# A change to a kernel

A Trainium2 kernel in raw Bass. Each change is traced through the code before it is run; then its result is given, and at the end why.

## The inputs

The reference program's inputs, by name, type and shape:

~~~text
L0_attn_x: float32 [1, 2048, 128]
L0_attn_Wq: float32 [128, 128]
L0_attn_bq: float32 [128]
L0_attn_Wk: float32 [128, 128]
L0_attn_bk: float32 [128]
L0_attn_Wv: float32 [128, 128]
L0_attn_bv: float32 [128]
L0_attn_q_conv: float32 [128, 4]
L0_attn_k_conv: float32 [128, 4]
L0_attn_v_conv: float32 [128, 4]
L0_attn_Wa: float32 [128, 16]
L0_attn_ba: float32 [16]
L0_attn_Wb: float32 [128, 16]
L0_attn_bb: float32 [16]
L0_attn_Wg: float32 [128, 128]
L0_attn_bg: float32 [128]
L0_attn_gn_scale: float32 [128]
L0_attn_gn_bias: float32 [128]
L0_attn_Wo: float32 [128, 128]
L0_attn_bo: float32 [128]
L0_ffn_Wr1: float32 [128, 64]
L0_ffn_br1: float32 [64]
L0_ffn_ln_scale: float32 [64]
L0_ffn_ln_bias: float32 [64]
L0_ffn_Wr2: float32 [64, 8]
L0_ffn_br2: float32 [8]
L0_ffn_W1: float32 [8, 128, 1024]
L0_ffn_b1: float32 [8, 1024]
L0_ffn_W2: float32 [8, 512, 128]
L0_ffn_b2: float32 [8, 128]
L1_attn_ln1_scale: float32 [128]
L1_attn_ln1_bias: float32 [128]
L1_attn_Wq: float32 [128, 16, 8]
L1_attn_bq: float32 [16, 8]
L1_attn_Wk: float32 [128, 16, 8]
L1_attn_bk: float32 [16, 8]
L1_attn_Wv: float32 [128, 16, 8]
L1_attn_bv: float32 [16, 8]
L1_attn_Wo: float32 [16, 8, 128]
L1_attn_bo: float32 [128]
L1_attn_ln2_scale: float32 [128]
L1_attn_ln2_bias: float32 [128]
L1_attn_W1: float32 [128, 512]
L1_attn_b1: float32 [512]
L1_attn_W2: float32 [512, 128]
L1_attn_b2: float32 [128]
L1_ffn_Win: float32 [128, 64]
L1_ffn_bin_: float32 [64]
L1_ffn_W1: float32 [64, 16]
L1_ffn_b1: float32 [64, 16]
L1_ffn_W2: float32 [64, 16]
L1_ffn_b2: float32 [64]
L1_ffn_Wout: float32 [64, 128]
L1_ffn_bout: float32 [128]
L2_attn_wq: float32 [128, 128]
L2_attn_wk: float32 [128, 128]
L2_attn_wv: float32 [128, 128]
L2_attn_wgq: float32 [128, 64]
L2_attn_wgk: float32 [128, 64]
L2_attn_wgv: float32 [128, 64]
L2_attn_r_out_w: float32 [64, 128]
L2_attn_gate_local_w: float32 [16, 8]
L2_attn_gate_remote_w: float32 [16, 8]
L2_attn_w_out: float32 [128, 128]
L2_ffn_W_r: float32 [128, 128]
L2_ffn_W_k: float32 [128, 128]
L2_ffn_W_v: float32 [128, 128]
L2_ffn_mu_r: float32 [128]
L2_ffn_mu_k: float32 [128]
L3_attn_Wq: float32 [128, 1024]
L3_attn_Wkv: float32 [128, 2048]
L3_attn_Wo: float32 [1024, 128]
L3_attn_bo: float32 [128]
L3_ffn_attn_nw: float32 [128]
L3_ffn_attn_nb: float32 [128]
L3_ffn_wg: float32 [128, 8]
L3_ffn_inter_w: float32 [8, 128, 512]
L3_ffn_inter_b: float32 [8, 512]
L3_ffn_output_w: float32 [8, 512, 128]
L3_ffn_output_b: float32 [8, 128]
L3_ffn_res_inter_w: float32 [128, 512]
L3_ffn_res_inter_b: float32 [512]
L3_ffn_res_output_w: float32 [512, 128]
L3_ffn_res_output_b: float32 [128]
L3_ffn_res_coef: float32 [128, 2]
~~~

## The kernel

This version passes the check below. Parts that the changes do not touch are left out, as marked.

~~~python
import math
from contextlib import ExitStack, contextmanager
import concourse.bass as bass
from concourse import mybir
F32 = mybir.dt.float32
ALU = mybir.AluOpType
ACT = mybir.ActivationFunctionType
AX = mybir.AxisListType
ds = bass.ds
P = 128
TOK = 2048
CH = 512
NCH = TOK // CH
NT = TOK // P
# ... lines 15 to 22 left out
def cs(c):
    return slice(c * CH, (c + 1) * CH)
@contextmanager
def stage(nc, *signals):
    sems = [nc.alloc_semaphore(f"{name}_{nc.next_id()}") for name in signals]
    with nc.Block() as block:
        yield (block, *sems)
    nc.clear_and_free_semaphores(sems)
    nc.all_engine_barrier()
# ... lines 32 to 44 left out
    at, n = {}, 0
# ... lines 46 to 48 left out
        at[name] = n
# ... lines 50 to 52 left out
    at, tiles = row_of_vectors()
    m.at = at
    m.ident = alloc("ident", [P, P])
# ... lines 56 to 94 left out
            def load(eng, names):
                for name in names:
                    tile, r = divmod(at[name], P)
                    src = inp[name]
                    if len(src.shape) == 2:
                        src = src.rearrange("a b -> (a b)")
                    w = SHORT.get(name, P)
                    eng.dma_start(rows[r:r + VECTORS[name], tile, 0:w], src.rearrange("(r c) -> r c", c=w))\
                       .then_inc(rows_loaded, 16)
# ... lines 104 to 132 left out
        ps = own.enter_context(psum(nc, "x_turned", [P, NCH, CH]))
# ... lines 134 to 147 left out
        ps = own.enter_context(psum(nc, "y_turned", [P, NCH, CH]))
# ... lines 149 to 167 left out
def layernorm(nc, m, src, dst, eps, width=P, scale=None, bias=None, after=None, loads=()):
# ... lines 169 to 237 left out
    sb = lambda name, shape: own.enter_context(sbuf(nc, name, shape))
# ... lines 239 to 248 left out
def l0_project(nc, m, r, w):
    with ExitStack() as own:
        sb = lambda name, shape: own.enter_context(sbuf(nc, name, shape))
# ... lines 252 to 255 left out
        ps = own.enter_context(psum(nc, "proj", [P, 2, 4, CH]))
# ... lines 257 to 259 left out
        QKV = ((r.q, "L0_attn_bq"), (r.k, "L0_attn_bk"), (r.bv, "L0_attn_bv"))
# ... lines 261 to 374 left out
        sb = lambda name, shape: own.enter_context(sbuf(nc, name, shape))
# ... lines 376 to 448 left out
        sb = lambda name, shape: own.enter_context(sbuf(nc, name, shape))
# ... lines 450 to 453 left out
        ps = own.enter_context(psum(nc, "group_sums", [P, CH]))
# ... lines 455 to 494 left out
EXPERTS = 8
FF = 512
FT = FF // P
# ... lines 498 to 501 left out
        sb = lambda name, shape: own.enter_context(sbuf(nc, name, shape))
# ... lines 503 to 579 left out
def expert_sum(nc, m, src, w1, w2, halves, b1, b2, wT, scan=None):
    HT = halves * FT
    with ExitStack() as own:
        sb = lambda name, shape: own.enter_context(sbuf(nc, name, shape))
# ... lines 584 to 590 left out
        part = sb("weighted", [P, 2, CH])
# ... lines 592 to 794 left out
        sb = lambda name, shape: own.enter_context(sbuf(nc, name, shape))
# ... lines 796 to 815 left out
        sb = lambda name, shape: own.enter_context(sbuf(nc, name, shape))
# ... lines 817 to 842 left out
        sb = lambda name, shape: own.enter_context(sbuf(nc, name, shape))
# ... lines 844 to 905 left out
def hidden_mlp(nc, m, src, wa, wb, b1, b2, base):
    with ExitStack() as own:
        hid = own.enter_context(sbuf(nc, "mlp_hidden", [P, 2, FT, CH]))
        ups, yps = own.enter_context(psum(nc, "mlp_up", [P, 4, CH])), own.enter_context(psum(nc, "mlp_down", [P, 2, CH]))
        with stage(nc, "up", "hidden", "down", "based", "added") as (block, up, hidden, down, based, added):
            @block.tensor
            def _(pe):
                for c in range(NCH):
# ... lines 914 to 919 left out
                    for f in range(FT):
                        pe.wait_ge(hidden, c * FT + f + 1)
                        mm = pe.matmul(yps[:, c % 2, :], wb[:, f, :], hid[:, c % 2, f, :], start=(f == 0), stop=(f == FT - 1))
# ... lines 923 to 943 left out
def layer1_attention(nc, m, inp):
    KEPS = 1e-3
    with ExitStack() as own:
        sb = lambda name, shape: own.enter_context(sbuf(nc, name, shape))
        y, q, xres = sb("l1_y", [P, TOK]), sb("phi_q", [P, TOK]), sb("x_res", [P, TOK])
        wq, wkv, wo, bkv = sb("w_q", [P, P]), sb("w_kv", [P, 2 * P]), sb("w_o", [P, P]), sb("b_kv", [1, 2 * P])
# ... lines 950 to 1016 left out
        with ExitStack() as inner:
            num = inner.enter_context(psum(nc, "numerator", [P, 2, CH]))
            den = inner.enter_context(psum(nc, "denominator", [P, 2, CH]))
            ops = inner.enter_context(psum(nc, "attn_proj", [P, 2, CH]))
            with stage(nc, "num_ready", "den_ready", "logged", "inverted", "attn_ready", "projected", "res_ready", "res_biased") as (
                    block, num_ready, den_ready, logged, inverted, attn_ready, projected, res_ready, res_biased):
                @block.tensor
                def _(pe):
                    def project(c):
                        pe.wait_ge(attn_ready, c + 1)
                        if c >= 2:
                            pe.wait_ge(res_ready, c - 1)
                        pe.matmul(ops[:, c % 2, :], wo[:], q[:, cs(c)], start=True, stop=True).then_inc(projected, 1)
# ... lines 1030 to 1068 left out
        sb = lambda name, shape: own.enter_context(sbuf(nc, name, shape))
# ... lines 1070 to 1151 left out
        sb = lambda name, shape: own.enter_context(sbuf(nc, name, shape))
# ... lines 1153 to 1159 left out
        ps = own.enter_context(psum(nc, "rk", [P, 4, CH]))
# ... lines 1161 to 1218 left out
WIN = 32
LAT, LH = 64, 8
NEG = -1e30
def l2_window(nc, m, inp, r):
    STEPS = TOK // (2 * WIN)
    KW = 2 * WIN
    with ExitStack() as own:
        sb = lambda name, shape: own.enter_context(sbuf(nc, name, shape))
# ... lines 1227 to 1231 left out
        wv = sb("w_v", [P, P])
# ... lines 1233 to 1242 left out
        tps = own.enter_context(psum(nc, "window_turned", [P, 2, CH]))
        ops = own.enter_context(psum(nc, "window_out", [P, 2, CH]))
        with stage(nc, "padded", "k_cut", "masks_set", "vmask_set", "q_masked", "x_copied", "v_raw", "scored",
# ... lines 1246 to 1258 left out
            def before(s, n):
                return isinstance(s, int) and s < n
            def at(t, s, off):
                return t[:, s * KW + off:s * KW + off + KW] if isinstance(s, int) else t[:, ds(s * KW + off, KW)]
            G8 = [P, 8, KW]
            @block.gpsimd
            def _(pool):
# ... lines 1266 to 1270 left out
                for q in range(4):
                    part = mask[q * WIN:(q + 1) * WIN, :]
# ... lines 1273 to 1275 left out
                for q in range(4):
                    part = mask[q * WIN:(q + 1) * WIN, :]
# ... lines 1278 to 1307 left out
            def _(pe):
                pe.wait_ge(k_cut, 4)
                pe.wait_ge(padded, 3)
                def front(s, par):
# ... lines 1312 to 1316 left out
                    for b in range(2):
                        mm = pe.matmul(vps[:, par, b * P:(b + 1) * P], xw[:, par, b].rearrange("p a j -> p (a j)"), wv[:],
                                       start=True, stop=True)
                    mm.then_inc(v_raw, 1)
                    for b in range(2):
                        keys = kg[:, :, (s * 2 + b) * WIN:(s * 2 + b + 2) * WIN] if isinstance(s, int) \
                            else kg[:, :, ds(s * KW + b * WIN, KW)]
                        mm = pe.matmul(sps[:, par, b * 256:(b + 1) * 256], qm[:, par, b].rearrange("p a i -> p (a i)"), keys,
                                       start=True, stop=True)
                    mm.then_inc(scored, 1)
                def back(s, k):
# ... lines 1328 to 1332 left out
                    for i in range(4):
                        mm = pe.transpose(tps[:, par, i * P:(i + 1) * P],
# ... lines 1335 to 1338 left out
                    for b in range(2):
                        for i in range(2):
                            mm = pe.matmul(ops[:, par, b * P:(b + 1) * P], vm[:, k, b, i, :], pt[:, par, 2 * b + i, :],
# ... lines 1342 to 1351 left out
            def _(act):
                def exp(s, k):
                    act.wait_ge(less_max, s + 1)
                    act.activation(x[:, k], x[:, k], ACT.Exp).then_inc(exped, 1)
                exp(0, 0)
                def body(s, k):
# ... lines 1358 to 1363 left out
                    act.activation(pt[:, par].rearrange("p a n -> p (a n)"), tps[:, par, :], ACT.Copy).then_inc(pt_ready, 1)
                steps(act, body)
            @block.vector
            def _(dve):
                for g in range(4):
                    dve.tensor_scalar(kg[:, g, WIN:], r.k[:], m.hdiv[:, g:g + 1], None, ALU.mult).then_inc(k_cut, 1)
                for i in range(2):
                    for pair in range(2):
# ... lines 1372 to 1374 left out
                        dve.wait_ge(vmask_set, 2 * (2 * i + pair) + 1)
                        dve.memset(vmask[i * 64:(i + 1) * 64, pair, 32 * g:32 * g + 32], 1.0).then_inc(vmask_set, 1)
                dve.wait_ge(vmask_set, 8)
                dve.wait_ge(masks_set, 12)
                def front(s, k):
# ... lines 1380 to 1383 left out
                    dve.wait_ge(v_raw, s + 1)
# ... lines 1385 to 1387 left out
                    dve.wait_ge(scored, s + 1)
# ... lines 1389 to 1401 left out
                def middle(s, k):
                    dve.wait_ge(exped, s + 1)
# ... lines 1404 to 1427 left out
def l2_latent(nc, m, inp, r):
# ... lines 1429 to 1431 left out
    with ExitStack() as own:
        sb = lambda name, shape: own.enter_context(sbuf(nc, name, shape))
# ... lines 1434 to 1447 left out
        tps = own.enter_context(psum(nc, "latent_turned", [P, 2, CH]))
        rps = own.enter_context(psum(nc, "latent_out", [LD, 2, CH]))
        with stage(nc, "mask_set", "pooled", "kv_raw", "blocks", "q_raw", "q_ready", "scored", "shifted", "maxed",
# ... lines 1451 to 1463 left out
            def before(n, k):
                return isinstance(n, int) and n < k
            def ahead(n, k=2):
# ... lines 1467 to 1470 left out
            def _(pool):
                pool.memset(lmask[:], 0.0).then_inc(mask_set, 1)
                pool.wait_ge(mask_set, 1)
                for q in range(4):
                    part = lmask[q * 32:(q + 1) * 32]
# ... lines 1476 to 1483 left out
            def _(pe):
# ... lines 1485 to 1489 left out
                def project(n):
                    if not before(n, 1):
                        pe.wait_ge(q_ready, n)
                    pe.matmul(qps[0:LD, 0:P], wg[:, 0, :], tile(m.xn, n), start=True, stop=True).then_inc(q_raw, 1)
                def score(n, par):
# ... lines 1495 to 1497 left out
                    pe.matmul(sps[:, par, :], gq[:, par, :], gk[:].rearrange("p h n -> p (h n)"), start=True, stop=True)\
                      .then_inc(scored, 1)
                def body(n, k):
# ... lines 1501 to 1509 left out
                    for i in range(4):
                        mm = pe.transpose(tps[:, par, i * P:(i + 1) * P],
                                          x[:, k, 2 * i:2 * i + 2, :].rearrange("p g j -> p (g j)"), m.ident[:])
                    mm.then_inc(turned, 1)
                    pe.wait_ge(pt_ready, n + 1)
                    for i in range(4):
                        mm = pe.matmul(rps[:, par, 0:P], gv[:, i, :], pt[:, par, i, :], start=(i == 0), stop=(i == 3))
                    mm.then_inc(out_raw, 1)
# ... lines 1518 to 1523 left out
            def _(act):
                def copy_q(n, par):
                    act.wait_ge(q_raw, n + 1)
                    if not before(n, 2):
                        act.wait_ge(scored, n - 1)
                    act.activation(gq[:, par, :], qps[0:LD, 0:P], ACT.Copy).then_inc(q_ready, 1)
                def exp(n, k):
                    act.wait_ge(less_max, n + 1)
                    act.activation(x[:, k], x[:, k], ACT.Exp).then_inc(exped, 1)
                def body(n, k):
# ... lines 1534 to 1541 left out
                    act.activation(pt[:, par].rearrange("p a n -> p (a n)"), tps[:, par, :], ACT.Copy).then_inc(pt_ready, 1)
# ... lines 1543 to 1548 left out
            def _(dve):
                CHUNK = TOK // NL
                dve.tensor_reduce(pm[:], m.xn[:].rearrange("p (n c) -> p n c", c=CHUNK), AX.X, ALU.add).then_inc(pooled, 1)
# ... lines 1552 to 1554 left out
                dve.tensor_copy(pool2[:], pm[:].unsqueeze(1).to_broadcast([P, 2, NL])).then_inc(pooled, 1)
                dve.wait_ge(kv_raw, 1)
                dve.tensor_tensor(gk[:], cps[0:LD, 0:NL].unsqueeze(1).to_broadcast([LD, LH, NL]),
                                  m.head_ones[0:LD, 0:LD].rearrange("p (h e) -> p h e", e=HD)[:, :, 0:1]
                                  .to_broadcast([LD, LH, NL]), ALU.mult).then_inc(blocks, 1)
# ... lines 1560 to 1569 left out
                def front(n, k):
# ... lines 1571 to 1574 left out
                    dve.wait_ge(scored, n + 1)
# ... lines 1576 to 1580 left out
                def middle(n, k):
                    dve.wait_ge(exped, n + 1)
# ... lines 1583 to 1601 left out
def layer2_attention(nc, m, inp):
    with ExitStack() as own:
        sb = lambda name, shape: own.enter_context(sbuf(nc, name, shape))
# ... lines 1605 to 1611 left out
        with ExitStack() as inner:
            r.k = inner.enter_context(sbuf(nc, "l2_k", [P, TOK]))
            with psum(nc, "qk_proj", [P, 2, NCH, CH]) as ps, stage(nc, "q_raw", "k_raw", "q_ready", "k_ready", "gates") as (
                    block, q_raw, k_raw, q_ready, k_ready, gates):
                @block.tensor
                def _(pe):
                    for c in range(NCH):
                        pe.matmul(ps[:, 0, c, :], w[:, 0, :], m.xn[:, cs(c)], start=True, stop=True).then_inc(q_raw, 1)
                        pe.matmul(ps[:, 1, c, :], w[:, 1, :], m.xn[:, cs(c)], start=True, stop=True).then_inc(k_raw, 1)
                @block.scalar
                def _(act):
                    for c in range(NCH):
                        act.wait_ge(q_raw, c + 1)
                        act.activation(r.q[:, cs(c)], ps[:, 0, c, :], ACT.Copy).then_inc(q_ready, 1)
                @block.vector
                def _(dve):
                    for i, name in enumerate(("L2_attn_gate_local_w", "L2_attn_gate_remote_w")):
                        dve.tensor_scalar(gate_w[:, i, :], m.head_ones[:], m.col(name), None, ALU.mult).then_inc(gates, 1)
                    for c in range(NCH):
                        dve.wait_ge(k_raw, c + 1)
# ... lines 1632 to 1638 left out
        with stage(nc, "logits", "gated", "rem_raw", "local_scaled", "rem_scaled", "mixed", "projected", "added") as (
                block, logits, gated, rem_raw, local_scaled, rem_scaled, mixed, projected, added):
            @block.tensor
            def _(pe):
                def project(c):
                    pe.wait_ge(mixed, c + 1)
                    if c >= 2:
                        pe.wait_ge(added, c - 1)
                    pe.matmul(ops[:, c % 2, :], w[:, 2, :], r.local[:, cs(c)], start=True, stop=True).then_inc(projected, 1)
# ... lines 1648 to 1682 left out
F16 = mybir.dt.float16
# ... lines 1684 to 1686 left out
        while i < len(a) and i * len(b) <= (j + early) * len(a):
            out.append(a[i])
            i += 1
        out.append(y)
    return out + a[i:]
def layer3_attention(nc, m, inp):
    H, DH = 16, 64
    SCALE, EPS = DH ** -0.5, 1e-8
    LIFT = 2.0 ** 14
    VW = 2 * DH + 1
    PAIRS = NT // 2
    LAG = 2
# ... lines 1699 to 1706 stand in the diff
    for p in range(2, NT + 2):
        for half in (1, 0):
            slot_of[p, half] = len(slots)
            slots.append((p, half))
    assert len(slots) % RING == 0
    for p in range(2):
        for half in (1, 0):
            slot_of[p, half] = slot_of[NT + p, half] - len(slots)
    def banks(p, half):
        s = slot_of[p, half] % RING
        return slice(2 * s, 2 * s + 2)
    exps_of = lambda p: (1, 0) if ORDER[p] >= NT // 2 else (0,)
    exps_before = lambda p: sum(len(exps_of(x)) for x in range(p))
    NEXP = exps_before(NT)
    exps_by = lambda p, half: exps_before(p) + exps_of(p).index(half) + 1
    def place(p):
        t = ORDER[p]
        return p // 2 % 2, (0 if p % 2 == 0 else ORDER[p - 1] + 1), t + 1
    held_by = lambda p: (p - 4, p - 3) if p in (0, 2) else (p - 4,)
    def wait(eng, sem, value):
        if not isinstance(value, int) or value > 0:
            eng.wait_ge(sem, value)
    def heads(eng, prologue, head, epilogue):
        prologue(lambda per_head, k, ahead=0: per_head * (ahead - 1) + k)
# ... lines 1731 to 1737 stand in the diff
        pair(H // 2 - 1, False, True)
        epilogue(lambda per_head, k, ahead=0: H * per_head + ahead * per_head + k)
    def heads_in_line(prologue, head, epilogue):
        prologue(lambda per_head, k, ahead=0: per_head * (ahead - 1) + k)
        for h in range(H):
            head(lambda per_head, k, ahead=0: (h + ahead) * per_head + k, h % 2, h, h == 0, h == H - 1)
        epilogue(lambda per_head, k, ahead=0: H * per_head + ahead * per_head + k)
    def shift(at, par, p, n=NT):
        d = p // n
# ... lines 1747 to 1756 stand in the diff
            ph, pl = sb("p_high", [P, 2, BLOCKS, P], F16), sb("p_low", [P, 2, BLOCKS, P], F16)
            pTh, pTl = sb("pT_high", [P, 2, BLOCKS, P], F16), sb("pT_low", [P, 2, BLOCKS, P], F16)
            tri = sb("past", [P, P])
            mx, bias = sb("half_max", [P, 2, 2]), sb("exp_bias", [P, NT])
            raw = sb("o_raw", [P, 2, NT, VW])
            den = sb("den", [P, 2, 2, NT])
# ... lines 1763 to 1774 stand in the diff
                PER_SLOT = NT // 4
                def turned_before(eng, turned, at, p):
                    for before in held_by(p):
                        now, _, b = shift(at, 0, before)
                        wait(eng, turned[b % 4], now(16 * PER_SLOT, turns_by(b)))
                @block.sync
                def _(sp):
# ... lines 1782 to 1789 stand in the diff
                        wait(sp, summed, at(PAIRS, p // 2 + 1 - 2))
                        sp.dma_start_transpose(pTh[:, buf, b0:b0 + n, :], flat(ph[:, buf, b0:b0 + n, :]))\
                          .then_inc(high_turned[p % 4], 16)
                    def turn_low(at, p):
                        buf, b0, n = place(p)
                        wait(sp, p_low, at(NT, p + 1))
# ... lines 1796 to 1818 stand in the diff
                        part = lambda a: raw[:, par, n, a:a + DH]
# ... lines 1820 to 1827 stand in the diff
                        wait(pool, exped, at(NEXP, exps_before(p + 1)))
                        diag = p32[:, buf, b0 + n - 1, :]
                        pool.tensor_tensor(diag, diag, tri[:], ALU.mult).then_inc(masked, 1)
                    def low(at, p):
                        buf, b0, n = place(p)
                        wait(pool, p_high, at(NT, p + 1))
                        turned_before(pool, low_turned, at, p)
                        pool.tensor_tensor(flat(pl[:, buf, b0:b0 + n, :]), flat(p32[:, buf, b0:b0 + n, :]),
                                           flat(ph[:, buf, b0:b0 + n, :]), ALU.subtract).then_inc(p_low, 1)
                    def prologue(at):
                        pool.memset(tri[:], 1.0).then_inc(const_set, 1)
                        pool.memset(v2[:, :, :, 2 * DH:VW], 1.0).then_inc(const_set, 1)
                        pool.wait_ge(const_set, 2)
# ... lines 1841 to 1858 stand in the diff
                    def free(at, p, half, first):
                        slot, ahead = slot_of[p, half] - RING, 0
                        if slot < 0:
                            slot, ahead = slot + len(slots), -1
                        if slots[slot] is None:
                            slot -= RING
                            if slot < 0:
                                slot, ahead = slot + len(slots), ahead - 1
                        p, half = slots[slot]
                        if first and ahead and p < NT:
                            return
                        now, _, p = shift(at, 0, p)
                        wait(pe, half_maxed, now(2 * NT, 2 * p + 2 - half, ahead))
# ... lines 1872 to 1902 stand in the diff
                                mm = pe.matmul(ps[:, b.start + i, :], q, k[:, par, cs(2 * half + i)], start=start, stop=not start)
                        mm.then_inc(scored, 1)
                    def products(pair):
                        return [(p, part, b) for p in (2 * pair, 2 * pair + 1) for part in range(2) for b in range(ORDER[p] + 1)]
                    def add_up(at, par, pair, piece, pieces):
                        work = products(pair)
                        mine = work[piece * len(work) // pieces:(piece + 1) * len(work) // pieces]
                        for p, part, b in mine:
                            buf, b0, n = place(p)
                            if b == 0:
                                wait(pe, (high_turned, low_turned)[part][p % 4], at(16 * PER_SLOT, turns_by(p)))
# ... lines 1914 to 1944 stand in the diff
                                    free(shift(at, 0, NT)[0], p, half, False)
                                scores(at, 1, NT + p, half)
                    def epilogue(at):
                        for pair in range(-LAG, 0):
                            now, v_par, k = shift(at, 0, pair, PAIRS)
                            add_up(now, v_par, k, 0, 1)
                    heads(pe, prologue, head, epilogue)
                @block.scalar
                def _(act):
# ... lines 1954 to 1968 stand in the diff
                        wait(act, p_low, at(NT, held_by(p)[-1] + 1))
                        for half in exps_of(p):
                            first, w = 8 * half, min(n - 8 * half, 8)
                            act.activation(flat(p32[:, buf, b0 + first:b0 + first + w, :]),
                                           flat(ps[:, banks(p, half), :])[:, 0:w * P], ACT.Exp,
                                           bias=bias[:, p:p + 1]).then_inc(exped, 1)
                    def split(at, p):
                        buf, b0, n = place(p)
                        wait(act, masked, at(NT, p + 1))
                        turned_before(act, high_turned, at, p)
                        act.activation(flat(ph[:, buf, b0:b0 + n, :]), flat(p32[:, buf, b0:b0 + n, :]), ACT.Copy)\
                           .then_inc(p_high, 1)
                    def out(at, par, pair):
                        wait(act, summed, at(PAIRS, pair + 1))
# ... lines 1983 to 1989 stand in the diff
                                out(*shift(at, par, s - LAG - 1, PAIRS))
# ... lines 1991 to 2003 stand in the diff
                            out(*shift(at, 0, pair, PAIRS))
                    heads(act, prologue, head, epilogue)
                @block.vector
                def _(dve):
# ... lines 2008 to 2026 stand in the diff
                        for half in (1, 0):
                            wait(dve, scored, now(2 * NT, 2 * p + 2 - half))
                            dve.tensor_reduce(mx[:, p % 2, half:half + 1], flat(ps[:, b[half], :]), AX.X, ALU.max, negate=True)\
                               .then_inc(half_maxed, 1)
                        wait(dve, half_maxed, now(2 * NT, 2 * p + 2))
                        wait(dve, exped, now(NEXP, exps_before(p + 1), -1))
                        dve.tensor_scalar(bias[:, p:p + 1], mx[:, p % 2, 0:1], mx[:, p % 2, 1:2], math.log(LIFT),
                                          ALU.min, ALU.add).then_inc(biased, 1)
                    def denominators(at, par):
                        wait(dve, o_out, at(PAIRS, PAIRS))
                        dve.tensor_scalar(den[:, par, 0, :], raw[:, par, :, 2 * DH], EPS * LIFT, None, ALU.add)\
# ... lines 2038 to 2055 stand in the diff
                        denominators(shift(at, 0, -1)[0], 1)
                    heads(dve, prologue, head, epilogue)
        wo = own.enter_context(sbuf(nc, "w_o3", [P, H * DH // P, P]))
        oT = own.enter_context(sbuf(nc, "o_T", [P, 2, CH]))
        tps = own.enter_context(psum(nc, "o_turned", [P, 2, CH]))
        ops = own.enter_context(psum(nc, "o_proj", [P, NCH, CH]))
        KT = H * DH // P
        load_all(nc, [(wo[:], inp["L3_attn_Wo"].rearrange("(k p) n -> p k n", p=P))])
        with stage(nc, "turned", "copied", "projected", "added") as (block, turned, copied, projected, added):
            @block.tensor
            def _(pe):
                def project(i):
                    c, k = divmod(i, KT)
                    pe.wait_ge(copied, i + 1)
                    pe.matmul(ops[:, c, :], wo[:, k, :], oT[:, i % 2, :], start=(k == 0), stop=(k == KT - 1)).then_inc(projected, 1)
                for i in range(NCH * KT):
                    c, k = divmod(i, KT)
# ... lines 2073 to 2079 stand in the diff
                project(NCH * KT - 1)
            @block.scalar
            def _(act):
                for i in range(NCH * KT):
                    act.wait_ge(turned, i + 1)
                    if i >= 2:
                        act.wait_ge(projected, i - 1)
                    act.activation(oT[:, i % 2, :], tps[:, i % 2, :], ACT.Copy).then_inc(copied, 1)
            @block.vector
            def _(dve):
                for c in range(NCH):
                    dve.wait_ge(projected, (c + 1) * KT)
                    dve.scalar_tensor_tensor(out=m.x[:, cs(c)], in0=ops[:, c, :], scalar=m.col("L3_attn_bo"),
                                             in1=m.x[:, cs(c)], op0=ALU.add, op1=ALU.add).then_inc(added, 1)
def build(nc, inp, out):
    with ExitStack() as own:
# ... lines 2096 to 2098 left out
        m.xn = alloc("xn_features", [P, TOK])
        constants(nc, m, inp, alloc, inp["L0_attn_x"])
        turn_in(nc, m)
        for branches in ((layer0,), (layer1_attention, layer1_ffn), (layer2_attention, layer2_ffn),
                         (layer3_attention, layer3_experts)):
            layernorm(nc, m, m.x, m.xn, LN_EPS)
# ... lines 2105 to 2108 left out
def kernel(**inputs):
# ... lines 2110 to 2115 left out
    for name in inputs:
        a = _np.ascontiguousarray(inputs[name])
        arrays[f"in_{name}_dram"] = a
        args[name] = nc.dram_tensor(f"in_{name}_dram", a.shape, _mybir.dt.from_np(a.dtype), kind="ExternalInput").ap()
# ... lines 2120 to 2124 left out
~~~

## The check

Each version is built for the chip and then run in the instruction-level simulator with its race detector on. The run must end, and the outputs must be finite and agree with the reference within bounds. A version can fail by a data race, a semaphore race, a deadlock, NaN or inf, wrong values, a read of memory that it has not written, or a refusal by the build. The simulator fills memory that was never written with NaN and refuses most reads of bytes that still belong to an earlier tile.

## Change 1, to the kernel above

~~~diff
--- before.py
+++ after.py
@@ -1699,8 +1699,9 @@
     ORDER = [NT - 1 - p // 2 if p % 2 == 0 else p // 2 for p in range(NT)]
     BLOCKS = NT + 1
     hi = slice(DH, P)
-    UNITS = [("q", c) for c in range(NCH)] + [("k", c) for c in range(NCH)] + [("v", i) for i in range(2)]
-    UNIT_AT = {(0, 0): 0, (1, 0): 1, (1, 1): 2, (2, 0): 3, (3, 0): 4, (3, 1): 5, (4, 0): 6, (5, 0): 7, (5, 1): 8, (6, 0): 9}
+    UNITS = [("k", 0), ("k", 1), ("k", 2), ("k", 3), ("q", 0), ("q", 3), ("q", 1), ("q", 2)]
+    unit_count = lambda u: u % NCH + 1
+    assert len(UNITS) == PAIRS
     UBANK, OBANK = 6, 7
     RING = 3
     slots, slot_of = [None], {}
@@ -1731,7 +1732,7 @@
         def pair(i, first, last):
             for par in range(2):
                 head(lambda per_head, k, ahead=0: i * (2 * per_head) + (par + ahead) * per_head + k,
-                     par, i * 2 + par, first and par == 0, last and par == 1)
+                     par, i, first and par == 0, last and par == 1)
         pair(0, True, False)
         with eng.Fori(1, H // 2 - 1) as i:
             pair(i, False, False)
@@ -1747,10 +1748,11 @@
         return (lambda per_head, k, ahead=0: at(per_head, k, ahead + d)), (par if d == 0 else 1 - par), p % n
     with ExitStack() as own:
         sb = lambda name, shape, dt=F32: own.enter_context(nc.sbuf_tensor(f"{name}_{nc.next_id()}", shape, dt))
-        o_all = sb("o_all", [P, NT, H * DH])
+        o_all = sb("o_all", [P, H // 2, NT, 2, DH])
         with ExitStack() as inner:
             sb = lambda name, shape, dt=F32: inner.enter_context(nc.sbuf_tensor(f"{name}_{nc.next_id()}", shape, dt))
-            wq, wk, wv = sb("w_q2", [P, 2, DH]), sb("w_k2", [P, 2, DH]), sb("w_v", [P, DH])
+            wq, wk, wv = sb("w_q2", [P, 2, 2, DH]), sb("w_k2", [P, 2, 2, DH]), sb("w_v", [P, H * DH])
+            v_all = o_all[:].bitcast(F16)
             qs2, kh2, kl2 = (sb(n, [P, 2, TOK], F16) for n in ("q_pair", "k_high", "k_low"))
             v2 = sb("v_pair", [P, 2, NT, VW], F16)
             p32 = sb("p", [P, 2, BLOCKS, P])
@@ -1763,12 +1765,12 @@
             ps = inner.enter_context(psum(nc, "scores", [P, 8, CH]))
             flat = lambda x: x.rearrange("p b c -> p (b c)")
             o_pair = ps[:, OBANK, :].rearrange("p (r c) -> p r c", r=2)
-            with stage(nc, "w_loaded", "const_set", "q_raw", "k_raw", "v_raw", "q_high", "q_low", "k_highs",
-                       "k_lows", "v_high", "v_low", "scored", "half_maxed", "biased", "exped", "masked",
+            with stage(nc, "wv_loaded", "w_loaded0", "w_loaded1", "const_set", "q_raw", "k_raw", "v_raw", "q_high", "q_low", "k_highs",
+                       "k_lows", "v_high", "v_low", "v_copied0", "v_copied1", "scored", "half_maxed", "biased", "exped", "masked",
                        "p_high", "p_low", "hT0", "hT1", "hT2", "hT3", "lT0", "lT1", "lT2", "lT3",
                        "summed", "o_out", "den_set", "den_inverted", "o_summed", "o_ready") as (
-                    block, w_loaded, const_set, q_raw, k_raw, v_raw, q_high, q_low, k_highs, k_lows, v_high, v_low,
-                    scored, half_maxed, biased, exped, masked, p_high, p_low,
+                    block, wv_loaded, w_loaded0, w_loaded1, const_set, q_raw, k_raw, v_raw, q_high, q_low, k_highs, k_lows, v_high, v_low,
+                    v_copied0, v_copied1, scored, half_maxed, biased, exped, masked, p_high, p_low,
                     hT0, hT1, hT2, hT3, lT0, lT1, lT2, lT3, summed, o_out, den_set, den_inverted, o_summed, o_ready):
                 high_turned, low_turned = (hT0, hT1, hT2, hT3), (lT0, lT1, lT2, lT3)
                 turns_by = lambda p: 16 * (p // 4 + 1)
@@ -1782,8 +1784,9 @@
                     def load(h):
                         for dst, src in ((wq, inp["L3_attn_Wq"]), (wk, inp["L3_attn_Wkv"])):
                             for r in range(2):
-                                sp.dma_start(dst[:, r, :], src[:, ds(h * DH, DH)]).then_inc(w_loaded, 16)
-                        sp.dma_start(wv[:], inp["L3_attn_Wkv"][:, ds(h * DH + H * DH, DH)]).then_inc(w_loaded, 16)
+                                sp.dma_start(dst[:, h % 2, r, :], src[:, ds(h * DH, DH)]).then_inc((w_loaded0, w_loaded1)[h % 2], 16)
+                    def copy_v(h):
+                        sp.dma_start(v2[:, h % 2, :, 0:2 * DH], v_all[:, h // 2, :, h % 2, :]).then_inc((v_copied0, v_copied1)[h % 2], 16)
                     def turn_high(at, p):
                         buf, b0, n = place(p)
                         wait(sp, p_high, at(NT, p + 1))
@@ -1796,23 +1799,28 @@
                         sp.dma_start_transpose(pTl[:, buf, b0:b0 + n, :], flat(pl[:, buf, b0:b0 + n, :]))\
                           .then_inc(low_turned[p % 4], 16)
                     def prologue(at):
+                        sp.dma_start(wv[:], inp["L3_attn_Wkv"][:, ds(H * DH, H * DH)]).then_inc(wv_loaded, 16)
                         load(0)
-                        sp.wait_ge(v_raw, 2)
                         load(1)
+                        sp.wait_ge(v_low, 2 * NT)
+                        copy_v(0)
                     def head(at, par, h, first, last):
                         for p in range(NT):
                             if not first or p >= 1:
                                 turn_low(*shift(at, par, p - 1)[::2])
                             turn_high(at, p)
-                        if h + 2 < H:
-                            sp.wait_ge(v_raw, at(2, 2, 1))
-                            load(h + 2)
+                            if p == 5 and not last:
+                                wait(sp, summed, at(PAIRS, 0))
+                                copy_v(h + 1)
+                                if h + 2 < H:
+                                    wait(sp, q_raw, at(NCH, NCH))
+                                    load(h + 2)
                     def epilogue(at):
                         turn_low(*shift(at, 0, -1)[::2])
                     heads_in_line(prologue, head, epilogue)
                 @block.gpsimd
                 def _(pool):
-                    def finish(at, par, h, piece):
+                    def finish(at, par, pair, piece):
                         n = slice(piece * NT // 2, (piece + 1) * NT // 2)
                         if piece == 0:
                             wait(pool, o_out, at(PAIRS, PAIRS))
@@ -1820,8 +1828,8 @@
                         pool.tensor_tensor(part(0), part(0), part(DH), ALU.add).then_inc(o_summed, 1)
                         wait(pool, o_summed, at(2, piece + 1))
                         wait(pool, den_inverted, at(1, 1))
-                        pool.tensor_tensor(o_all[:, n, ds(h * DH, DH)], part(0),
-                                           den[:, par, 1, n].unsqueeze(2).to_broadcast([P, NT // 2, DH]), ALU.mult)\
+                        pool.tensor_tensor(o_all[:, ds(pair, 1), n, par, :], part(0).unsqueeze(1),
+                                           den[:, par, 1, n].unsqueeze(1).unsqueeze(3).to_broadcast([P, 1, NT // 2, DH]), ALU.mult)\
                             .then_inc(o_ready, 1)
                     def mask(at, p):
                         buf, b0, n = place(p)
@@ -1841,18 +1849,18 @@
                         pool.affine_select(out=tri[:], in_=tri[:], compare_op=ALU.is_ge, fill=0.0, base=0,
                                            pattern=[[-1, P]], channel_multiplier=1).then_inc(const_set, 1)
                         pool.wait_ge(const_set, 3)
-                    def head(at, par, h, first, last):
+                    def head(at, par, i, first, last):
                         for p in range(NT):
                             mask(at, p)
                             if not first or p >= 1:
                                 low(*shift(at, par, p - 1)[::2])
                             if not first and p in (8, 10):
                                 before, before_par, _ = shift(at, par, -1)
-                                finish(before, before_par, h - 1, (p - 8) // 2)
+                                finish(before, before_par, i if par else i - 1, (p - 8) // 2)
                     def epilogue(at):
                         low(*shift(at, 0, -1)[::2])
                         for piece in range(2):
-                            finish(shift(at, 0, -1)[0], 1, H - 1, piece)
+                            finish(shift(at, 0, -1)[0], 1, H // 2 - 1, piece)
                     heads(pool, prologue, head, epilogue)
                 @block.tensor
                 def _(pe):
@@ -1872,31 +1880,26 @@
                         if half in exps_of(p):
                             wait(pe, exped, now(NEXP, exps_by(p, half), ahead))
                     def unit_free(at, u):
-                        ahead = 1
-                        if u == 0:
-                            u, ahead = len(UNITS), 0
-                        kind, k = UNITS[u - 1]
-                        done, each = {"q": (q_low, NCH), "k": (k_lows, NCH), "v": (v_low, 2)}[kind]
-                        wait(pe, done, at(each, k + 1, ahead))
-                    def project(at, u, b):
+                        kind = UNITS[u - 1][0]
+                        wait(pe, q_low if kind == "q" else k_lows, at(NCH, unit_count((u - 1) % PAIRS), 1 if u else 0))
+                    def project(at, par, u, b):
                         kind, c = UNITS[u]
                         if u == 0:
-                            wait(pe, w_loaded, at(80, 80, 1))
-                        if kind == "v":
-                            for n in range(8):
-                                mm = pe.matmul(ps[:, b, n * DH:(n + 1) * DH], m.xn[:, (8 * c + n) * P:(8 * c + n + 1) * P],
-                                               wv[:], start=True, stop=True)
-                            mm.then_inc(v_raw, 1)
-                        else:
-                            w, done = (wq, q_raw) if kind == "q" else (wk, k_raw)
-                            pe.matmul(ps[:, b, :], w[:].rearrange("p r d -> p (r d)"), m.xn[:, cs(c)],
-                                      start=True, stop=True).then_inc(done, 1)
+                            wait(pe, (w_loaded0, w_loaded1)[par], at(32, 64 - 32 * par, 1))
+                        w, done = (wq, q_raw) if kind == "q" else (wk, k_raw)
+                        pe.matmul(ps[:, b, :], w[:, par, :, :].rearrange("p r d -> p (r d)"), m.xn[:, cs(c)],
+                                  start=True, stop=True).then_inc(done, 1)
+                    def values(n, g, b):
+                        pe.matmul(ps[:, b, :], m.xn[:, n * P:(n + 1) * P], wv[:, g * CH:(g + 1) * CH],
+                                  start=True, stop=True).then_inc(v_raw, 1)
                     def scores(at, par, p, half):
                         b = banks(p, half)
                         now, par, p = shift(at, par, p)
                         if p == 0 and half == 1:
+                            wait(pe, k_lows, now(NCH, NCH))
+                            wait(pe, q_low, now(NCH, 2))
+                        if p == NT // 2 and half == 1:
                             wait(pe, q_low, now(NCH, NCH))
-                            wait(pe, k_lows, now(NCH, NCH))
                         q = qs2[:, par, ORDER[p] * P:(ORDER[p] + 1) * P]
                         for k, start in ((kh2, True), (kl2, False)):
                             for i in range(2):
@@ -1914,31 +1917,35 @@
                             if (p, part, b) == work[0]:
                                 wait(pe, o_out, at(PAIRS, pair))
                                 if pair == 0:
-                                    wait(pe, v_low, at(2, 2))
+                                    wait(pe, const_set, 3)
+                                    wait(pe, (v_copied0, v_copied1)[par], at(8, 16 - 8 * par))
                             mm = pe.matmul(o_pair[:, p % 2, 0:VW], (pTh, pTl)[part][:, buf, b0 + b, :], v2[:, par, b, :],
                                            start=(part == 0 and b == 0), stop=(part == 1 and b == n - 1))
                         if piece == pieces - 1:
                             mm.then_inc(summed, 1)
-                    def head(at, par, h, first, last):
+                    def head(at, par, i, first, last):
                         for s in range(PAIRS):
                             for i in range(2):
                                 for half in (1, 0):
                                     if not (last and s == PAIRS - 1):
                                         free(at, 2 * s + 2 + i, half, first)
                                         scores(at, par, 2 * s + 2 + i, half)
-                                    if half == 1 and (s, i) in UNIT_AT and not last:
-                                        unit_free(at, UNIT_AT[s, i])
-                                        project(at, UNIT_AT[s, i], UBANK)
+                                    if (i, half) == (0, 1) and not last:
+                                        unit_free(at, s)
+                                        project(at, 1 - par, s, UBANK)
                                     if (i, half) != (0, 1) and (not first or s >= LAG):
                                         now, v_par, pair = shift(at, par, s - LAG, PAIRS)
                                         add_up(now, v_par, pair, 2 * i + 1 - half - 1, 3)
                     def prologue(at):
+                        pe.wait_ge(wv_loaded, 16)
+                        for u in range(2 * NT):
+                            if u >= 8:
+                                pe.wait_ge(v_low, u - 7)
+                            values(u // 2, u % 2, u % 8)
                         for u in range(len(UNITS)):
-                            if u >= 2:
-                                pe.wait_ge(q_low, min(u - 1, NCH))
-                                if u - 1 > NCH:
-                                    pe.wait_ge(k_lows, u - 1 - NCH)
-                            project(at, u, UBANK + u % 2)
+                            pe.wait_ge(v_low, 2 * NT - 7 + u)
+                            project(at, 0, u, u % 8)
+                        pe.wait_ge(q_low, NCH)
                         for p in range(2):
                             for half in (1, 0):
                                 if (p, half) == (1, 0):
@@ -1954,15 +1961,15 @@
                     def high(at, par, u, b):
                         kind, c = UNITS[u]
                         if kind == "q":
-                            wait(act, q_raw, at(NCH, c + 1, 1))
+                            wait(act, q_raw, at(NCH, unit_count(u), 1))
                             act.activation(qs2[:, par, cs(c)], ps[:, b, :], ACT.Copy, scale=SCALE).then_inc(q_high, 1)
-                        elif kind == "k":
-                            wait(act, k_raw, at(NCH, c + 1, 1))
+                        else:
+                            wait(act, k_raw, at(NCH, unit_count(u), 1))
                             act.activation(kh2[:, par, cs(c)], ps[:, b, :], ACT.Copy).then_inc(k_highs, 1)
-                        else:
-                            wait(act, v_raw, at(2, c + 1, 1))
-                            act.activation(v2[:, par, 8 * c:8 * c + 8, 0:DH],
-                                           ps[:, b, :].rearrange("p (n d) -> p n d", d=DH), ACT.Copy).then_inc(v_high, 1)
+                    def values_high(n, g, b):
+                        act.wait_ge(v_raw, 2 * n + g + 1)
+                        act.activation(v_all[:, 4 * g:4 * g + 4, n, :, 0:DH], ps[:, b, :].rearrange("p (h r d) -> p h r d", r=2, d=DH),
+                                       ACT.Copy).then_inc(v_high, 1)
                     def exp(at, p):
                         buf, b0, n = place(p)
                         wait(act, biased, at(NT, p + 1))
@@ -1983,7 +1990,7 @@
                         if pair == 0:
                             wait(act, o_ready, at(2, -2))
                         act.activation(raw[:, par, 2 * pair:2 * pair + 2, :], o_pair[:, :, 0:VW], ACT.Copy).then_inc(o_out, 1)
-                    def head(at, par, h, first, last):
+                    def head(at, par, i, first, last):
                         for s in range(PAIRS):
                             exp(at, 2 * s)
                             if not first or s > LAG:
@@ -1991,13 +1998,15 @@
                             for i in range(2):
                                 if i:
                                     exp(at, 2 * s + 1)
+                                if i and not last:
+                                    high(at, 1 - par, s, UBANK)
                                 if not first or s + i:
                                     split(*shift(at, par, 2 * s + i - 1)[::2])
-                                if (s, i) in UNIT_AT and not last:
-                                    high(at, 1 - par, UNIT_AT[s, i], UBANK)
                     def prologue(at):
+                        for u in range(2 * NT):
+                            values_high(u // 2, u % 2, u % 8)
                         for u in range(len(UNITS)):
-                            high(at, 0, u, UBANK + u % 2)
+                            high(at, 0, u, u % 8)
                     def epilogue(at):
                         split(*shift(at, 0, -1)[::2])
                         for pair in range(-LAG - 1, 0):
@@ -2008,19 +2017,18 @@
                     def low(at, par, u, b):
                         kind, c = UNITS[u]
                         if kind == "q":
-                            wait(dve, q_high, at(NCH, c + 1, 1))
+                            wait(dve, q_high, at(NCH, unit_count(u), 1))
                             low_part = qs2[hi, par, cs(c)]
                             dve.scalar_tensor_tensor(out=low_part, in0=ps[hi, b, :], scalar=SCALE, in1=low_part,
                                                      op0=ALU.mult, op1=ALU.subtract).then_inc(q_low, 1)
-                        elif kind == "k":
-                            wait(dve, k_highs, at(NCH, c + 1, 1))
+                        else:
+                            wait(dve, k_highs, at(NCH, unit_count(u), 1))
                             dve.tensor_tensor(kl2[:, par, cs(c)], ps[:, b, :], kh2[:, par, cs(c)], ALU.subtract)\
                                .then_inc(k_lows, 1)
-                        else:
-                            wait(dve, v_high, at(2, c + 1, 1))
-                            dve.tensor_tensor(v2[:, par, 8 * c:8 * c + 8, DH:2 * DH],
-                                              ps[:, b, :].rearrange("p (n d) -> p n d", d=DH),
-                                              v2[:, par, 8 * c:8 * c + 8, 0:DH], ALU.subtract).then_inc(v_low, 1)
+                    def values_low(n, g, b):
+                        dve.wait_ge(v_high, 2 * n + g + 1)
+                        dve.tensor_tensor(v_all[:, 4 * g:4 * g + 4, n, :, DH:2 * DH], ps[:, b, :].rearrange("p (h r d) -> p h r d", r=2, d=DH),
+                                          v_all[:, 4 * g:4 * g + 4, n, :, 0:DH], ALU.subtract).then_inc(v_low, 1)
                     def maxima(at, p):
                         b = [banks(p, half) for half in range(2)]
                         now, _, p = shift(at, 0, p)
@@ -2038,18 +2046,20 @@
                            .then_inc(den_set, 1)
                         wait(dve, den_set, at(1, 1))
                         dve.reciprocal(den[:, par, 1, :], den[:, par, 0, :]).then_inc(den_inverted, 1)
-                    def head(at, par, h, first, last):
+                    def head(at, par, i, first, last):
                         for s in range(PAIRS):
                             for i in range(2):
                                 if not (last and s == PAIRS - 1):
                                     maxima(at, 2 * s + 2 + i)
-                                if (s, i) in UNIT_AT and not last:
-                                    low(at, 1 - par, UNIT_AT[s, i], UBANK)
+                                if i and not last:
+                                    low(at, 1 - par, s, UBANK)
                             if s == 3 and not first:
                                 denominators(*shift(at, par, -1)[:2])
                     def prologue(at):
+                        for u in range(2 * NT):
+                            values_low(u // 2, u % 2, u % 8)
                         for u in range(len(UNITS)):
-                            low(at, 0, u, UBANK + u % 2)
+                            low(at, 0, u, u % 8)
                         for p in range(2):
                             maxima(at, NT + p)
                     def epilogue(at):
@@ -2073,7 +2083,7 @@
                     if i >= 2:
                         pe.wait_ge(copied, i - 1)
                     for n in range(4):
-                        mm = pe.transpose(tps[:, i % 2, n * P:(n + 1) * P], o_all[:, ORDER.index(4 * c + n), k * P:(k + 1) * P], m.ident[:])
+                        mm = pe.transpose(tps[:, i % 2, n * P:(n + 1) * P], o_all[:, k, ORDER.index(4 * c + n), :, :].rearrange("p r d -> p (r d)"), m.ident[:])
                     mm.then_inc(turned, 1)
                     if i:
                         project(i - 1)
~~~

### Trace

1. The hunks in order.
- `UNITS` becomes k0..k3, q0, q3, q1, q2; `unit_count(u) = u % 4 + 1`.
- `pair` hands `i` to `head` in place of the head number.
- `o_all` becomes `[P, 8, 16, 2, 64]`; `wq`, `wk` gain a parity axis; `wv` is `[P, 1024]`; `v_all` is `o_all` as F16.
- New semaphores `wv_loaded`, `w_loaded0/1`, `v_copied0/1`.
- SP: `load` by parity, new `copy_v`, new prologue, loads at `p == 5`.
- Pool: `finish` writes `o_all[:, ds(pair, 1), n, par, :]`.
- PE: `unit_free`, `project`, `values`, split `scores` waits, `add_up` waits, prologue over banks 0..7.
- ACT and DVE: `values_high`, `values_low`, `high` and `low` at `i == 1`.
- The last stage reads `o_all[:, k, ...]`.

2. Layout. `v_all` has last dimension 128 F16, the same 256 bytes as one `o_all[:, pair, n, par, :]`. In `values`, column `g*512 + h*128 + r*64 + d` is head `8g + 2h + r`, written to pair `4g + h`, slot `r`: head `2*pair + r`. `copy_v(h)` reads `[h // 2, :, h % 2]` into `v2[..., 0:128]`, F16 to F16, runs of 256 bytes, so no cast on SP. The last stage's `(r d)` of pair `k` is columns `k*128..`, the rows of `wo[:, k]`. Added space: 3840 bytes for `wv`, 1024 for `wq`/`wk`; the total cannot be formed. The broadcast `[P, 1, 8, 64]` matches the output shape.

3. Prologue values. `u = 8` reuses bank 0 after `v_low >= 1`; `u = 31` waits for 24, the reader of `u = 23`, bank 7. ACT waits `v_raw >= u + 1`, DVE `v_high >= u + 1`, so the two never share a bank at once. Projection `u` into bank `u` waits `v_low >= 25 + u`, the last reader of value `24 + u`. At `u = 7` that is 32, the full count.

4. Prologue scores. `pe.wait_ge(q_low, NCH)` needs units 4..7 done; these DVE instructions follow the four k lows in the queue, and the first `scores` also waits `k_lows >= now(4, 4)` = 4 before any matmul. All eight banks are drained before scores write them. `o_pair` in bank 7 is first written much later by PE.

5. Do the weight waits count correctly? Each load adds 64 to its parity semaphore. Prologue: `32*0 + 64` = 64 on `w_loaded0`. Head 0 projects with `par = 1`: `32*1 + 32` = 64 on `w_loaded1`. Head 1, `par = 0`: `32*2 + 64` = 128, loads 0 and 2. Head 14: `32*15 + 32` = 512, eight odd loads. Each wait is a full total. `load(h + 2)` is issued only after `q_raw >= 4h + 4`, every projection of head `h`; q2 is the last unit, and the Trainium skill, "PSUM — Partial Sum Buffer", states that matmuls complete in program order, so the k readers of `wk` are done too. PE's wait for load `h` lies before those matmuls, so the next increments follow it.

6. `v_copied`. Head `h` even: `8h + 16` = 16, 32, ..; odd: `8h + 8` = 16 at `h = 1`, 128 at `h = 15`. Both equal 16 times the copies so far. `copy_v(h + 1)` waits `summed >= 8h`: every `add_up` of head `h - 1`, the last reader of that `v2` parity and the owner of the previous wait on the same semaphore. For `h = 0` the buffer is fresh and `v_low >= 32` was waited earlier on SP. The ones column is disjoint from `0:128` and covered by `const_set >= 3`.

7. Does `finish` overwrite values still to be copied? It writes head `h - 1` only: `par = 1` gives pair `i`, slot 0; `par = 0` gives pair `i - 1`, slot 1; the epilogue pair 7, slot 1. Those bytes were read by `copy_v(h - 1)`. Chain: PE waits `v_copied` at pair 0, `summed`, ACT `out`, `o_out >= at(PAIRS, PAIRS)` waited by Pool at piece 0; piece 1 follows in Pool's queue. The copy is complete before either write.

8. `unit_free` on bank 6. In head `h`, `u = 1..4` wait `k_lows >= 4(h+1) + u`; `u = 5..7` wait `q_low >= 4(h+1) + 1..3`; `u = 0` takes `UNITS[-1]`, count 4, ahead 0: `q_low >= 4h + 4`, the previous last unit. Each names the reader of the preceding unit. ACT and DVE use `unit_count(u)`, the position within the kind, which matches the increments.

9. Are the split q waits enough? `ORDER` is 15, 0, 14, 1, 13, 2, 12, 3, 11, 4, 10, 5, 9, 6, 8, 7. Positions 0..7 lie in chunks 3 and 0, the first two q units: count 2. Positions 8..15 lie in chunks 2 and 1: count 4, waited at `p == 8, half == 1`, the first of them.

10. Are the other-parity buffers free? `high` at `s = 0` of head `h` writes `kh2[:, 1 - par]`, last read by scores of head `h - 1` at its `s = 6`. The project that raises `k_raw` comes later on PE, and its increment fires on completion in order. Scores for head `h + 1` at `s = 7` read chunks 3 and 0 while q2 lands in chunk 2, disjoint columns.

11. Deadlock through the moved `high`? At `s = 7` PE: scores(16, half 1) needs `k_lows` and two q lows, from `s <= 5`. `unit_free(7)` needs `low` of `s = 6`, which follows `maxima(15)` on DVE and `high(6)`, which follows `exp(13)` on ACT. `maxima(15)` needs scores(15), issued at `s = 6`. In general `unit_free(s)` needs `exp(2s - 1)` and `maxima(2s + 1)`, fed from PE steps `s - 2` and `s - 1`. DVE's `low(s)` follows `maxima(2s + 3)` and needs `exp(2s + 1)`, whose `biased` came a step earlier and whose `p_low` wait is four positions back. No cycle appears.

12. Deadlock through SP? After `turn_high(5)` it waits `summed >= 8h`, reached at PE `s = 1`, which needs transposes of positions 14, 15 of head `h - 1`, issued by `p = 0`. `q_raw >= 4h + 4` was met in the previous head. PE needs `load(h + 2)` at the start of head `h + 1` and `copy_v(h + 1)` at its `s = 2`. The Trainium skill, "Debugging Trainium Hangs", says a transpose hangs beside remote writes; `copy_v` is local, and "DMA: Bandwidth & Descriptors" says a transpose beside ordinary DMAs needs nothing.

13. Names. PE's `head` takes `i` and shadows it in the loop without using the argument. Pool uses `i - 1` as a register expression inside `Fori`; `first` excludes pair −1. `heads_in_line` still passes `h` to SP.

14. Every new wait equals a full count and each reused buffer has a chain. The riskiest new access is Pool's write into `o_all` over bytes that `copy_v` reads as F16, closed by `wait(pool, o_out, at(PAIRS, PAIRS))` behind PE's `v_copied` wait. What remains open is SBUF space, which cannot be summed. The version is forecast to pass.

Verdict before the run: it passes the check (chance of passing: 77 in 100).

### Result

The version failed with a data race.

~~~text
RaceCondition: Single-core race (core 0)
WRITE(v_pair_8181) without proper synchronization with prior op WRITE(v_pair_8181) which is Pool instruction #282, but this WRITE is only synchronized with Pool instructions through #280. The current op is SDMA packets on HWDGE queue of SP (qSPDynamicHW) engines 0,1,2,3,4,5,6,7,8,9,10,11,12,13,14,15 (#75 on engine 0).
The two writes touch different bytes of one aligned 4-byte SBUF block, which the hardware read-modify-writes as a unit.
Prior Instruction I-9621 :  PL Memset out=[dt.float16@v_pair_8181_set+128:[[4128, 128], [129, 32]]] mode=Const constant=15360  update:S[const_set_8196]++1
Current Instruction I-8242 :  SP DMACopy wait:S[v_low_8205]>=32 out=[dt.float16@v_pair_8181_set:[[4128, 128], [129, 16], [1, 128]]] in=[dt.float16@o_all_8174_set:[[32768, 128], [256, 16], [1, 128]]] queue=qSPDynamicHW mode=Copy oob_is_err=True cce_op=AluOpType.bypass single_packet=False ant_dge_precooked=False  update:S[v_copied0_8206]+=16
~~~

## Trying a fix

The message pairs two writes to `v_pair`: `copy_v(0)` on SP, which waits only for `v_low` >= 32, and Pool's memset of `v2[:, :, :, 2 * DH:VW]`, instruction #282, while SP is ordered only through Pool #280. A row is 129 F16 elements, 258 bytes. On even rows the ones element shares its 4-byte word with the next row's first element; on odd rows, with its own row's element 127. The elements are disjoint, the words are not. The new `copy_v` set this off, and PE's `wait(pe, const_set, 3)` does not hold SP. SP must wait for the memset before its first copy. Waiting for the full `const_set` count of 3 there also covers `copy_v(1)` and all later copies, which follow in SP's queue.

~~~diff
--- before.py
+++ after.py
@@ -1803,4 +1803,5 @@
                         load(0)
                         load(1)
+                        sp.wait_ge(const_set, 3)
                         sp.wait_ge(v_low, 2 * NT)
                         copy_v(0)
~~~

The ones column is then complete before any copy touches a word it shares, for both parities. Pool's three constant instructions wait for nothing from SP, so no cycle arises, and 3 is the last value `const_set` reaches. Copied data of two rows never share a word. Space and counts stay as they were. The remaining risk is a second race hidden behind this one, perhaps in the reuse of `o_all` or of the weight buffers, though their chains recount correctly. Chance of passing: 86 in 100.

The patched version passed the check.

The pass confirms that the missing order between Pool's memset and SP's copies was the fault; the patched version was not run on a chip. The wait cures it and keeps the change whole. The full count also waits for `affine_select` on `tri`, which the copies do not need; 2 would cover both memsets. Padding a row of `v2` to 130 elements is another place to mend.

## Why change 1 failed

The message shows the deciding rule: an engine's write and a DMA's write to different bytes of one aligned 4-byte SBUF block conflict when nothing orders them.

Before the change ACT and DVE wrote `v2[..., 0:128]`. The passing kernel has the same memset, and no printed wait orders it before their prologue writes. The change made the writer a DMA, which is likely what triggers the rule; no run tested that.

Harm on a chip is unsettled. The Trainium skill, "DMA: Bandwidth & Descriptors", says that below 512 B the DMA does a read-modify-write, and these runs are 256 B. "SBUF — State Buffer" reports exact bytes for DMAs of bf16 that start 2 bytes past a 4-byte boundary.

The trace in hindsight. Step 6 reached the pair and dismissed it: "The ones column is disjoint from `0:128` and covered by `const_set >= 3`." That wait stands on PE in `add_up`; it orders PE's read after the memset, not SP's write. "For `h = 0` the buffer is fresh" overlooks that Pool's memset also writes it in the same stage. For `copy_v(1)`, the copy that sentence is about, this does no harm: SP has by then waited for `p_high`, which follows `masked` and so Pool's constants. `copy_v(0)` has no such wait before it. Disjoint elements were taken as independent without working out bytes.

SP's chain to `copy_v(0)` through `v_low`, `v_high`, `v_raw` and `wv_loaded` never touches Pool. Step 14's "each reused buffer has a chain" is therefore false for `v2`, and it ranked the wrong access as riskiest. Its "Every new wait equals a full count" is also false as written: PE's `now(NCH, 2)` on `q_low` and the prologue's waits on `v_low` are partial counts, harmless because DVE alone raises those semaphores, in order. The counts of steps 3, 5, 8 and 9 hold. The patched version leaves them as they were and passes.

To carry over. When a change makes a DMA write part of an SBUF tile of 1- or 2-byte elements that another engine also writes, compute the byte offsets: disjoint elements can share an aligned 4-byte word, as the columns here do with an odd row length. Where they do, the two writes must be ordered, in either direction, for example by a wait or a chain of waits; a wait that holds only the later reader does not order them.
